# A change to a kernel

A Trainium2 kernel in raw Bass. Each change is traced through the code before it is run; then its result is given, and at the end why.

## The inputs

From the reference program:

~~~python
kernel_name = 'mk_dlrm_tower_d1_rec_r8_99ea77'
~~~

The reference program's inputs, by name, type and shape:

~~~text
r_dense_features: float32 [512, 128]
ids: int32 [512, 26]
tbl_0: float32 [1250, 128]
tbl_1: float32 [12500, 128]
tbl_2: float32 [1000, 128]
tbl_3: float32 [1000, 128]
tbl_4: float32 [1000, 128]
tbl_5: float32 [1250, 128]
tbl_6: float32 [12500, 128]
tbl_7: float32 [125000, 128]
tbl_8: float32 [12500, 128]
tbl_9: float32 [1000, 128]
tbl_10: float32 [1000, 128]
tbl_11: float32 [1250, 128]
tbl_12: float32 [12500, 128]
tbl_13: float32 [12500, 128]
tbl_14: float32 [1250, 128]
tbl_15: float32 [1250, 128]
tbl_16: float32 [1250, 128]
tbl_17: float32 [1000, 128]
tbl_18: float32 [1000, 128]
tbl_19: float32 [1250, 128]
tbl_20: float32 [1000, 128]
tbl_21: float32 [12500, 128]
tbl_22: float32 [1000, 128]
tbl_23: float32 [1250, 128]
tbl_24: float32 [1250, 128]
tbl_25: float32 [1250, 128]
W_top1: float32 [607, 512]
b_top1: float32 [512]
W_top2: float32 [512, 256]
b_top2: float32 [256]
W_top3: float32 [256, 1]
~~~

## The kernel

This version passes the check below.

~~~python
import concourse.bass as bass
from concourse import mybir
from contextlib import ExitStack
P = 128
B, D = 512, 128
TABLES = 26
F = TABLES + 1
TILES = B // P
S, Q = 4, 32
BLOCK = 32
PER_DMA = P // BLOCK
BLOCKS = B // BLOCK
R = P // BLOCK
E = Q // R
ONEHOT = [2, 0, 5, 3, 4, 9, 10, 17, 18, 20, 22]
SHARED = 1
NOH = len(ONEHOT)
ROWS = [1000] + [1250] * 2 + [1000] * 8
GROUPS = [(0,), (1, 2), (3, 4), (5, 6)]
PAIRS_OF_LAST = [(7, 8), (9, 10)]
LAST = PAIRS_OF_LAST[0] + PAIRS_OF_LAST[1]
HALF_B = B // 2
CHUNKS = [8] + [10] * 2 + [8] * 8
LAST_K = [rows - P * (chunks - 1) for rows, chunks in zip(ROWS, CHUNKS)]
MAX_CHUNKS = max(CHUNKS)
EDGE = 96
GROUP_CHUNKS = [CHUNKS[g[0]] for g in GROUPS]
GROUP_START = [sum(GROUP_CHUNKS[:g]) for g in range(len(GROUPS) + 1)]
LAST_CHUNKS = CHUNKS[LAST[0]]
HALF_START = [GROUP_START[-1], GROUP_START[-1] + LAST_CHUNKS]
PIECES = [[(0, 2), (2, 4), (4, 8)]] + [[(0, 5), (5, 10)]] * 2 + [[(0, 8)]] * 8
PIECE_ORDER = [(i, k) for g in GROUPS + PAIRS_OF_LAST for k in range(len(PIECES[g[0]])) for i in g]
OH_BUFS, ID_BUFS = 8, 3
SPREAD = 3
OUT_GROUPS = len(GROUPS)
OUT_TILE = [OUT_GROUPS + 2, OUT_GROUPS + 4, OUT_GROUPS + 5]
RING = 36
RING_AT = []
for chunks in CHUNKS:
    at = RING_AT[-1] + CHUNKS[len(RING_AT) - 1] if RING_AT else 0
    RING_AT.append(at if at + chunks <= RING else 0)
BEFORE = [max((j for j in range(i) if RING_AT[j] < RING_AT[i] + CHUNKS[i] and RING_AT[i] < RING_AT[j] + CHUNKS[j]),
              default=None) for i in range(NOH)]
EDGE_CHUNKS = [RING_AT[i] + CHUNKS[i] - 1 for i in range(NOH)
               if not any(RING_AT[j] <= RING_AT[i] + CHUNKS[i] - 1 < RING_AT[j] + CHUNKS[j] for j in range(i))]
GATHERED = [t for t in range(TABLES) if t not in ONEHOT]
GATHERED.insert(3, ONEHOT[SHARED])
NGA = len(GATHERED)
NWIDE = 4
LOOKUPS = ONEHOT
LAST_SLOT = LAST[0] - 1
IN_SLOTS = ONEHOT[:SHARED] + ONEHOT[SHARED + 1:LAST[0]] + [ONEHOT[pair[j]] for j in range(2) for pair in PAIRS_OF_LAST]
SLOTS = [t + 1 for t in IN_SLOTS] + [0] + [t + 1 for t in GATHERED]
DENSE_SLOT = NOH - 1
DMAS = NGA // PER_DMA - 1
TILE_DMAS = NWIDE + R * DMAS
WIDE_SLOT = DENSE_SLOT + 1
GATHER_SLOT = WIDE_SLOT + NWIDE
SHARED_SLOT = WIDE_SLOT + NWIDE - 1
UNIT_DMAS = [NWIDE, NWIDE, NWIDE - 1, NWIDE - 1]
assert DMAS == NWIDE - 1
ROW_BUFS = 7
FP = 32
G1 = F - 1
PAIRS = F * (F - 1) // 2
PAIR_CHUNKS = 3
PC = PAIRS // PAIR_CHUNKS
H1, H2 = 512, 256
M1, M2 = H1 // P, H2 // P
BANK = 512
PACK = 5
STARTS = range(1, F - 1, PACK)
def rectangle(a):
    return [(f, g) for g in range(a, min(a + PACK, F)) for f in range(a)]
def diagonal(n):
    return [(a + i, a + i + n) for a in STARTS for i in range(PACK - n)]
PACKED = {}
ORDER = []
for part, members in ([(("rectangle", a), rectangle(a)) for a in (*STARTS, F - 1)]
                      + [(("diagonal", n), diagonal(n)) for n in range(1, PACK)]):
    PACKED[part] = len(ORDER)
    ORDER += members
assert len(ORDER) == len(set(ORDER)) == PAIRS
LATE = 14
ACT_CHUNKS = {1: 2, 2: 2, 3: 1}
PACED = 27
UNITS = []
for tile in range(TILES):
    UNITS.append((tile, None, 0, UNIT_DMAS[tile]))
    for r in range(R):
        UNITS.append((tile, r, NWIDE + r * DMAS, DMAS))
tile, r, first, count = UNITS.pop()
UNITS += [(tile, r, first, count - 1), (tile, r, first + count - 1, 1)]
NU = len(UNITS)
def units_for(t, r):
    return NU if (t, r) == (TILES - 1, R - 1) else t * (R + 1) + r + 2
def landed(u):
    return 16 * sum(UNITS[v][3] for v in range(u % ROW_BUFS, u + 1, ROW_BUFS))
def tower(nc, ids_gather, ids_oh, dense, tables, gather_tables, w1_dense, w1_pairs, b1, w2, b2, w3, y):
    f32, f32r, i32 = mybir.dt.float32, mybir.dt.float32r, mybir.dt.int32
    ALU, ACT = mybir.AluOpType, mybir.ActivationFunctionType
    with ExitStack() as ctx:
        def sb(name, shape, dt=f32):
            return ctx.enter_context(nc.sbuf_tensor(name, shape, dt))
        def sem(name):
            return ctx.enter_context(nc.semaphore(name))
        ids_sb = sb("ids_sb", [P, TILES + 1, TILE_DMAS], i32)
        index = sb("index", [P, TILES * TILE_DMAS], i32)
        ids_real = sb("ids_real", [P, B], f32r)
        select = sb("select", [P, SPREAD, P], f32r)
        ids_rep = sb("ids_rep", [P, ID_BUFS, 2, B])
        ids_rows = ids_rep[0:SPREAD, ID_BUFS - 1, 0, :].bitcast(i32)
        dense_sb = sb("dense_sb", [P, TILES, D])
        dense_t = dense_sb.rearrange("d t (s q) -> d t s q", s=S)
        rows = sb("rows", [P, ROW_BUFS, NWIDE, D])
        feat = sb("feat", [P, TILES, Q, S, FP])
        ident = sb("ident", [P, P])
        row_no_i = sb("row_no_i", [P, 2, MAX_CHUNKS], i32)
        row_no = sb("row_no", [P, 2, MAX_CHUNKS])
        minus_row_no = sb("minus_row_no", [P, 2, MAX_CHUNKS])
        raw = sb("raw", [P, RING, D])
        hi = sb("hi", [P, RING, D], f32r)
        lo = sb("lo", [P, RING, D], f32r)
        onehot = sb("onehot", [P, OH_BUFS, 2, B], f32r)
        turned = sb("turned", [P, G1, Q])
        packed = sb("packed", [P, PAIRS])
        pairsT = sb("pairsT", [PC, PAIR_CHUNKS, P])
        w1_dense_sb = sb("w1_dense_sb", [P, 2, H1])
        w1_pairs_sb = sb("w1_pairs_sb", [PC, PAIR_CHUNKS, H1])
        w2_sb = sb("w2_sb", [P, M1, H2])
        w3_sb = sb("w3_sb", [P, M2])
        b1_sb = sb("b1_sb", [P, M1])
        b2_sb = sb("b2_sb", [P, M2])
        h1 = sb("h1", [P, M1, P])
        h2 = sb("h2", [P, M2, P])
        y_sb = ids_rep[0:1, 0, 0, :]
        ps = ctx.enter_context(nc.psum_tensor("ps", [P, 8, BANK], f32))
        ps_unit = [ps[:, 0], ps[:, 1]]
        ps_gram = [ps[:, 6:8], ps[:, 2:4]]
        ps_gram_rows = [banks.rearrange("p k (i f) -> p (k i) f", f=FP) for banks in ps_gram]
        ps_zt = ps[:, 4]
        ps_mlp = ps[:, 5]
        ps_lookup = [ps[:, 2 + 2 * (g % 2):2 + 2 * (g % 2) + len(members)] for g, members in enumerate(GROUPS)]
        ps_last = [[ps[:, 2 + 2 * half + j].rearrange("d (i b) -> d i b", i=2) for j in range(2)] for half in range(2)]
        ps_ids = [ps[:, 6], ps[:, 7], ps[:, 3]]
        ps_dense = ps[:, 6]
        h1_sums = [[(ps_mlp, ps_zt)[m // (M1 // 2)][:, m % (M1 // 2) * P:(m % (M1 // 2) + 1) * P] for m in range(M1)]
                   for t in range(TILES - 1)]
        h1_sums.append([bank[:, 0:P] for bank in (*ps_unit, ps_gram[0][:, 1], ps_gram[0][:, 0])])
        ids_landed, ids_rows_landed, dense_landed = sem("ids_landed"), sem("ids_rows_landed"), sem("dense_landed")
        w1_landed, w23_landed = sem("w1_landed"), sem("w23_landed")
        raw_landed = [[sem(f"raw_landed{i}_{k}") for k in range(len(PIECES[i]))] for i in range(NOH)]
        rows_landed = [sem(f"rows_landed{i}") for i in range(ROW_BUFS)]
        ident_ready, edge_ready = sem("ident_ready"), sem("edge_ready")
        row_no_i_ready, row_no_ready, minus_row_no_ready = (sem("row_no_i_ready"), sem("row_no_ready"),
                                                            sem("minus_row_no_ready"))
        index_ready, dense_weights_ready = sem("index_ready"), sem("dense_weights_ready")
        ids_blank = sem("ids_blank")
        ids_real_ready, select_ready, ids_spread, ids_rep_ready = (sem("ids_real_ready"), sem("select_ready"),
                                                                   sem("ids_spread"), sem("ids_rep_ready"))
        ids_rep_landed = [sem(f"ids_rep_landed{g}") for g in range(len(GROUPS) + len(PAIRS_OF_LAST))]
        hi_ready, lo_ready, onehot_ready, onehot_used = (sem("hi_ready"), sem("lo_ready"), sem("onehot_ready"),
                                                         sem("onehot_used"))
        distance_ready, onehot_a_ready = sem("distance_ready"), sem("onehot_a_ready")
        lookup_out, last_out, pass_done = sem("lookup_out"), sem("last_out"), sem("pass_done")
        dense_done, dense_out = sem("dense_done"), sem("dense_out")
        unit_done, unit_out = sem("unit_done"), sem("unit_out")
        gram_done = sem("gram_done")
        turned_ready, packed_v, packed_a = sem("turned_ready"), sem("packed_v"), sem("packed_a")
        zt_done, zt_out = sem("zt_done"), sem("zt_out")
        h1a_done, h1b_done, h1a_out, h1b_out = sem("h1a_done"), sem("h1b_done"), sem("h1a_out"), sem("h1b_out")
        h2a_done, h2b_done, h2a_out, h2b_out = sem("h2a_done"), sem("h2b_done"), sem("h2a_out"), sem("h2b_out")
        gathers_issued = sem("gathers_issued")
        y_done, y_out, y_stored = sem("y_done"), sem("y_out"), sem("y_stored")
        def slot_of_all_rows(slot, b0, b1):
            return feat[:, :, :, :, slot].rearrange("d t q s -> d (t q s)")[:, b0:b1]
        def slot_pairs(a, b0, b1):
            return feat[:, :, :, :, a:a + 2].rearrange("d t q s i -> d (t q s) i")[:, b0:b1]
        def columns(g):
            return slice(HALF_B if SHARED in GROUPS[g] else 0, len(GROUPS[g]) * B)
        def ids_of(g):
            return ids_rep[:, g % ID_BUFS].rearrange("p i b -> p (i b)")[:, columns(g)]
        def onehot_of(g, j):
            return onehot[:, j % OH_BUFS].rearrange("p i b -> p (i b)")[:, columns(g)]
        def slots_of_last(half, j, b0, b1):
            return slot_pairs(LAST_SLOT + 2 * j, half * HALF_B + b0, half * HALF_B + b1)
        def hi_order(i, k):
            return PIECE_ORDER.index((i, k)) + 1
        def made(g, c):
            starts = GROUP_START[:-1] + HALF_START
            return starts[g] + c + 1 - sum(n for h, n in ACT_CHUNKS.items() if h < g)
        def made_by_act(g, c):
            return sum(n for h, n in ACT_CHUNKS.items() if h <= g) - GROUP_CHUNKS[g] + c + 1
        def all_used(i):
            return GROUP_START[next(g for g, members in enumerate(GROUPS) if i in members) + 1]
        block = ctx.enter_context(nc.Block())
        @block.gpsimd
        def _(pool):
            pool.iota(row_no_i[:, 0, 0:7], pattern=[[1, 7]], base=0, channel_multiplier=7).then_inc(row_no_i_ready, 1)
            pool.iota(row_no_i[:, 0, 7:8], pattern=[[1, 1]], base=7 * P, channel_multiplier=1).then_inc(row_no_i_ready, 1)
            pool.memset(ident[:, :], 0.0).then_inc(ident_ready, 1)
            pool.wait_ge(ident_ready, 1)
            pool.affine_select(out=ident[:, :], in_=ident[:, :], compare_op=ALU.not_equal, fill=1.0, base=0,
                               pattern=[[-1, P]], channel_multiplier=1).then_inc(ident_ready, 1)
            pool.iota(row_no_i[:, 1, 0:9], pattern=[[1, 9]], base=0, channel_multiplier=9).then_inc(row_no_i_ready, 1)
            pool.iota(row_no_i[:, 1, 9:10], pattern=[[1, 1]], base=9 * P, channel_multiplier=1).then_inc(row_no_i_ready, 1)
            pool.wait_ge(index_ready, 1)
            for u, (t, r, first, count) in enumerate(UNITS):
                if u >= ROW_BUFS:
                    pool.wait_ge(unit_done, u - ROW_BUFS + 1)
                for m in range(count):
                    n = t * TILE_DMAS + first + m
                    pool.indirect_dma_start(
                        out=rows[:, u % ROW_BUFS, m, :], out_offset=None, in_=gather_tables,
                        in_offset=bass.IndirectOffsetOnAxis(ap=index[:, n:n + 1], axis=0)
                    ).then_inc(rows_landed[u % ROW_BUFS], 16)
                    if sum(unit[3] for unit in UNITS[:u]) + m < PACED:
                        pool.engine_nop().then_inc(gathers_issued, 1)
        @block.sync
        def _(sp):
            sp.dma_start(ids_sb[:, :, :], ids_gather).then_inc(ids_landed, 16)
            sp.dma_start(ids_rows[:, :], ids_oh[0:SPREAD, :]).then_inc(ids_rows_landed, 16)
            def load_ids(g):
                if g >= ID_BUFS:
                    sp.wait_ge(onehot_ready, made(g - ID_BUFS + 1, -1))
                    if g > ID_BUFS:
                        sp.wait_ge(onehot_a_ready, made_by_act(g - ID_BUFS, GROUP_CHUNKS[g - ID_BUFS] - 1))
                a = (GROUPS + PAIRS_OF_LAST)[g][0]
                sp.dma_start(ids_rep[:, g % ID_BUFS].rearrange("p i b -> p (i b)").bitcast(i32),
                             ids_oh[a:a + 2, :].rearrange("i b -> (i b)").partition_broadcast(P)
                             ).then_inc(ids_rep_landed[g], 16)
            def load_table(i, k):
                a, b = PIECES[i][k]
                n = CHUNKS[i] - 1
                if k == 0 and BEFORE[i] is not None:
                    sp.wait_ge(lo_ready, hi_order(BEFORE[i], len(PIECES[BEFORE[i]]) - 1))
                at = RING_AT[i]
                main = min(b, n)
                sp.dma_start(raw[:, at + a:at + main],
                             tables[LOOKUPS[i]][0:P * n, :].rearrange("(p c) d -> p c d", c=n)[:, a:main]
                             ).then_inc(raw_landed[i][k], 16)
                if b > n:
                    sp.dma_start(raw[0:LAST_K[i], at + n], tables[LOOKUPS[i]][P * n:ROWS[i], :]
                                 ).then_inc(raw_landed[i][k], 16)
            sp.wait_ge(edge_ready, len(EDGE_CHUNKS))
            for k in range(3):
                load_table(0, k)
            for k in range(2):
                load_table(1, k)
                load_table(2, k)
            sp.wait_ge(ids_real_ready, 1)
            load_ids(2)
            load_table(3, 0)
            sp.dma_start(dense_sb[:, :, :], dense.rearrange("(t p) d -> p t d", p=P)).then_inc(dense_landed, 16)
            load_table(4, 0)
            load_ids(3)
            load_table(5, 0)
            load_table(6, 0)
            load_ids(4)
            load_table(7, 0)
            load_table(8, 0)
            load_ids(5)
            load_table(9, 0)
            load_table(10, 0)
            sp.dma_start(w1_dense_sb[:, :, :], w1_dense.rearrange("(k p) n -> p k n", p=P)).then_inc(w1_landed, 16)
            sp.dma_start(w1_pairs_sb[:, :, :], w1_pairs.rearrange("(k p) n -> p k n", p=PC)).then_inc(w1_landed, 16)
            sp.dma_start(b1_sb[:, :], b1).then_inc(w1_landed, 16)
            sp.dma_start(w2_sb[:, :, :], w2.rearrange("(k p) n -> p k n", p=P)).then_inc(w23_landed, 16)
            sp.dma_start(w3_sb[:, :], w3).then_inc(w23_landed, 16)
            sp.dma_start(b2_sb[:, :], b2).then_inc(w23_landed, 16)
            sp.wait_ge(y_out, TILES)
            sp.dma_start(y.rearrange("b o -> o b"), y_sb[:, :]).then_inc(y_stored, 16)
            sp.wait_ge(y_stored, 16)
        @block.scalar
        def _(act):
            def make_select():
                act.wait_ge(ident_ready, 2)
                nc.scalar.activation(select[:, :, :], ident[:, 0:SPREAD].unsqueeze(2).to_broadcast([P, SPREAD, P]),
                                     ACT.Copy).then_inc(select_ready, 1)
            def copy_ids(i):
                act.wait_ge(ids_spread, i + 1)
                nc.scalar.activation(ids_rep[:, (i + 1) // 2, (i + 1) % 2 if i else 0, :], ps_ids[i],
                                     ACT.Copy).then_inc(ids_rep_ready, 1)
            def high_part(i, k=0):
                if k == 0 and BEFORE[i] is not None:
                    act.wait_ge(onehot_used, all_used(BEFORE[i]))
                a, b = PIECES[i][k]
                act.wait_ge(raw_landed[i][k], 32 if b == CHUNKS[i] else 16)
                at = RING_AT[i]
                nc.scalar.activation(hi[:, at + a:at + b], raw[:, at + a:at + b], ACT.Copy).then_inc(hi_ready, 1)
            def lookup_evacuate(g):
                act.wait_ge(onehot_used, GROUP_START[g + 1])
                a = IN_SLOTS.index(ONEHOT[GROUPS[g][-1]]) + 1 - len(GROUPS[g])
                if len(GROUPS[g]) == 1:
                    step = nc.scalar.activation(slot_of_all_rows(a, 0, B), ps_lookup[g][:, 0], ACT.Copy)
                elif SHARED in GROUPS[g]:
                    nc.scalar.activation(slot_of_all_rows(SHARED_SLOT, HALF_B, B), ps_lookup[g][:, 0, HALF_B:B], ACT.Copy)
                    step = nc.scalar.activation(slot_of_all_rows(a + 1, 0, B), ps_lookup[g][:, 1], ACT.Copy)
                else:
                    step = nc.scalar.activation(slot_pairs(a, 0, B), ps_lookup[g].rearrange("d i b -> d b i"), ACT.Copy)
                step.then_inc(lookup_out, 1)
            def act_one_hot(g, c):
                j, kind = GROUP_START[g] + c, 0 if CHUNKS[GROUPS[g][0]] == CHUNKS[0] else 1
                ids, out = ids_of(g), onehot_of(g, j)
                if g >= 2:
                    act.wait_ge(ids_rep_landed[g], 16)
                    ids = ids.bitcast(i32)
                act.wait_ge(onehot_used, j - OH_BUFS + 1)
                nc.scalar.activation(out, ids, ACT.Abs, bias=minus_row_no[:, kind, c:c + 1]).then_inc(distance_ready, 1)
                act.wait_ge(distance_ready, made_by_act(g, c))
                nc.scalar.activation(out, out, ACT.Relu, bias=1.0, scale=-1.0).then_inc(onehot_a_ready, 1)
            def last_evacuate(half, j, b0, b1):
                act.wait_ge(pass_done, half + 1)
                nc.scalar.activation(slots_of_last(half, j, b0, b1),
                                     ps_last[half][j][:, :, b0:b1].rearrange("d i b -> d b i"),
                                     ACT.Copy).then_inc(lookup_out, 1)
            def dense_evacuate():
                act.wait_ge(dense_done, 1)
                nc.scalar.activation(slot_of_all_rows(DENSE_SLOT, 0, B), ps_dense, ACT.Copy).then_inc(dense_out, 1)
                nc.scalar.activation(dense_t[:, :, :, :].rearrange("d t s q -> d t q s"),
                                     ps_dense.rearrange("d (t q s) -> d t q s", t=TILES, s=S), ACT.Copy).then_inc(dense_out, 1)
            def unit_evacuate(u):
                t, r, first, count = UNITS[u]
                act.wait_ge(unit_done, u + 1)
                if r is None:
                    out = feat[:, t, :, :, WIDE_SLOT:WIDE_SLOT + count].rearrange("d q s f -> d (q s) f")
                    step = nc.scalar.activation(out, ps_unit[u % 2][:, 0:count * P].rearrange("d (f b) -> d b f", f=count),
                                                ACT.Copy)
                else:
                    slot = GATHER_SLOT + (first - NWIDE - r * DMAS) * PER_DMA
                    out = (feat[:, t, r * E:(r + 1) * E, :, slot:slot + count * PER_DMA]
                           .rearrange("d e s f -> d (e s) f"))
                    step = nc.scalar.activation(out, ps_unit[u % 2][:, 0:count * P].rearrange("d (f b) -> d b f", b=BLOCK),
                                                ACT.Copy)
                step.then_inc(unit_out, 1)
            def pack_rectangles(starts):
                for a in starts:
                    n = min(PACK, F - a)
                    at = PACKED["rectangle", a]
                    step = nc.scalar.activation(packed[:, at:at + n * a].rearrange("p (g f) -> p g f", f=a),
                                                turned[:, a - 1:a - 1 + n, 0:a], ACT.Copy)
                return step
            def pack_tile(t):
                act.wait_ge(turned_ready, 2 * t + 1)
                if t:
                    act.wait_ge(zt_done, t)
                pack_rectangles([a for a in (*STARTS, F - 1) if a >= LATE])
                act.wait_ge(turned_ready, 2 * t + 2)
                pack_rectangles([a for a in STARTS if a < LATE]).then_inc(packed_a, 1)
            def h1_first_half(t):
                act.wait_ge(h1a_done, t + 1)
                if t == 0:
                    act.wait_ge(w1_landed, 48)
                for m in range(M1 // 2):
                    last = nc.scalar.activation(h1[:, m, :], h1_sums[t][m], ACT.Relu, bias=b1_sb[:, m:m + 1])
                last.then_inc(h1a_out, 1)
            def h2_first_half(t):
                act.wait_ge(h2a_done, t + 1)
                if t == 0:
                    act.wait_ge(w23_landed, 48)
                nc.scalar.activation(h2[:, 0, :], ps_mlp[:, 0:P], ACT.Relu, bias=b2_sb[:, 0:1]).then_inc(h2a_out, 1)
            make_select()
            copy_ids(0)
            high_part(0, 0)
            high_part(0, 1)
            high_part(0, 2)
            copy_ids(1)
            copy_ids(2)
            high_part(1, 0)
            high_part(2, 0)
            high_part(1, 1)
            high_part(2, 1)
            lookup_evacuate(0)
            act.wait_ge(minus_row_no_ready, 1)
            act_one_hot(1, 8)
            high_part(3)
            act_one_hot(1, 9)
            high_part(4)
            unit_evacuate(0)
            unit_evacuate(1)
            high_part(5)
            act_one_hot(2, 6)
            high_part(6)
            act_one_hot(2, 7)
            lookup_evacuate(1)
            unit_evacuate(2)
            high_part(7)
            high_part(8)
            act_one_hot(3, 7)
            lookup_evacuate(2)
            unit_evacuate(3)
            unit_evacuate(4)
            high_part(9)
            high_part(10)
            lookup_evacuate(3)
            dense_evacuate()
            unit_evacuate(5)
            last_evacuate(0, 0, 0, P)
            last_evacuate(0, 1, 0, P)
            unit_evacuate(6)
            last_evacuate(0, 0, P, HALF_B)
            last_evacuate(0, 1, P, HALF_B)
            unit_evacuate(7)
            unit_evacuate(8)
            pack_tile(0)
            unit_evacuate(9)
            last_evacuate(1, 0, 0, HALF_B)
            unit_evacuate(10)
            h1_first_half(0)
            pack_tile(1)
            unit_evacuate(11)
            h2_first_half(0)
            unit_evacuate(12)
            unit_evacuate(13)
            h1_first_half(1)
            unit_evacuate(14)
            h2_first_half(1)
            pack_tile(2)
            unit_evacuate(15)
            unit_evacuate(16)
            h1_first_half(2)
            unit_evacuate(17)
            unit_evacuate(18)
            h2_first_half(2)
            unit_evacuate(19)
            unit_evacuate(20)
            pack_tile(3)
            h1_first_half(3)
            h2_first_half(3)
        @block.vector
        def _(dve):
            def low_part(i, k):
                if k == 0 and BEFORE[i] is not None:
                    dve.wait_ge(onehot_used, all_used(BEFORE[i]))
                dve.wait_ge(hi_ready, hi_order(i, k))
                a, b = RING_AT[i] + PIECES[i][k][0], RING_AT[i] + PIECES[i][k][1]
                nc.vector.tensor_tensor(lo[:, a:b], raw[:, a:b], hi[:, a:b].bitcast(f32),
                                        ALU.subtract).then_inc(lo_ready, 1)
            def one_hots(g, c0, c1):
                ids = ids_of(g)
                if c0 == 0 and g < 2:
                    dve.wait_ge(ids_rep_ready, (1, SPREAD)[g])
                elif c0 == 0:
                    dve.wait_ge(ids_rep_landed[g], 16)
                if g >= 2:
                    ids = ids.bitcast(i32)
                kind = 0 if CHUNKS[GROUPS[g][0]] == CHUNKS[0] else 1
                for c in range(c0, c1):
                    j = GROUP_START[g] + c
                    if j >= OH_BUFS:
                        dve.wait_ge(onehot_used, j - OH_BUFS + 1)
                    nc.vector.tensor_scalar(onehot_of(g, j), ids, row_no[:, kind, c:c + 1], None,
                                            ALU.is_equal).then_inc(onehot_ready, 1)
            def last_one_hots(half, c0, c1):
                if half == 0 and c0 == 0:
                    dve.wait_ge(ids_rep_landed[len(GROUPS)], 16)
                    dve.wait_ge(ids_rep_landed[len(GROUPS) + 1], 16)
                first = len(GROUPS) % ID_BUFS
                ids = ids_rep[:, first:first + 2].rearrange("p g i b -> p (g i) b").bitcast(i32)
                for c in range(c0, c1):
                    j = HALF_START[half] + c
                    if half == 1 and c == LAST_CHUNKS - 1:
                        dve.wait_ge(pass_done, 1)
                    else:
                        dve.wait_ge(onehot_used, j - OH_BUFS + 1)
                    nc.vector.tensor_scalar(onehot[:, j % OH_BUFS].rearrange("p i (k b) -> p (i k) b", k=2),
                                            ids[:, :, half * HALF_B:(half + 1) * HALF_B], row_no[:, 0, c:c + 1], None,
                                            ALU.is_equal).then_inc(onehot_ready, 1)
            def last_evacuate():
                dve.wait_ge(pass_done, 2)
                nc.vector.tensor_copy(slots_of_last(1, 1, 0, HALF_B),
                                      ps_last[1][1].rearrange("d i b -> d b i")).then_inc(last_out, 1)
            def turn(t):
                dve.wait_ge(gram_done, (t + 1) * R)
                if t:
                    dve.wait_ge(packed_a, t)
                    dve.wait_ge(packed_v, t)
                for a, b in ((LATE, F), (1, LATE)):
                    nc.vector.transpose(turned[:, a - 1:b - 1, :], ps_gram_rows[t % 2][:, :, a - 1:b - 1]
                                        .rearrange("p q g -> p g q")).then_inc(turned_ready, 1)
            def pack_diagonals(t):
                dve.wait_ge(turned_ready, 2 * t + 2)
                if t:
                    dve.wait_ge(zt_done, t)
                for n in range(1, PACK):
                    at, k = PACKED["diagonal", n], PACK - n
                    last = nc.vector.tensor_copy(
                        packed[:, at:at + k * len(STARTS)].rearrange("p (k i) -> p k i", i=k),
                        bass.AP(tensor=turned, offset=n * Q + 1,
                                ap=[[G1 * Q, P], [PACK * (Q + 1), len(STARTS)], [Q + 1, k]]))
                last.then_inc(packed_v, 1)
            def zt_evacuate(t):
                dve.wait_ge(zt_done, t + 1)
                for a, b in ((0, 1), (1, PAIR_CHUNKS)):
                    nc.vector.tensor_copy(pairsT[:, a:b, :], ps_zt[0:PC, a * P:b * P]
                                          .rearrange("p (c b) -> p c b", b=P)).then_inc(zt_out, 1)
            def h1_second_half(t):
                for m in range(M1 // 2, M1):
                    dve.wait_ge(h1b_done, t + 1 + (m - M1 // 2 if t == TILES - 1 else 0))
                    nc.vector.tensor_scalar(h1[:, m, :], h1_sums[t][m], b1_sb[:, m:m + 1], 0.0,
                                            ALU.add, ALU.max).then_inc(h1b_out, 1)
            def let_gathers_in(n):
                dve.wait_ge(gathers_issued, n)
            def h2_second_half(t):
                dve.wait_ge(h2b_done, t + 1)
                if t == 0:
                    dve.wait_ge(w23_landed, 48)
                nc.vector.tensor_scalar(h2[:, 1, :], ps_zt[:, 0:P], b2_sb[:, 1:2], 0.0,
                                        ALU.add, ALU.max).then_inc(h2b_out, 1)
            def y_evacuate(t):
                dve.wait_ge(y_done, t + 1)
                nc.vector.tensor_copy(y_sb[0:1, t * P:(t + 1) * P].rearrange("o (q s) -> o s q", s=S),
                                      ps_mlp[0:1, 0:P].rearrange("o (s q) -> o s q", s=S)).then_inc(y_out, 1)
            for at in EDGE_CHUNKS:
                nc.vector.memset(raw[EDGE:P, at, :], 0.0).then_inc(edge_ready, 1)
            nc.vector.memset(ids_real[:, :].bitcast(f32), 0.0).then_inc(ids_blank, 1)
            dve.wait_ge(row_no_i_ready, 4)
            nc.vector.tensor_copy(row_no[:, 0, 0:8], row_no_i[:, 0, 0:8]).then_inc(row_no_ready, 1)
            nc.vector.tensor_copy(row_no[:, 1, :], row_no_i[:, 1, :]).then_inc(row_no_ready, 1)
            dve.wait_ge(ids_landed, 16)
            nc.vector.tensor_tensor(index[:, :].rearrange("p (t m) -> p t m", m=TILE_DMAS), ids_sb[:, 0:TILES, :],
                                    ids_sb[:, TILES:TILES + 1, :].to_broadcast([P, TILES, TILE_DMAS]),
                                    ALU.add).then_inc(index_ready, 1)
            dve.wait_ge(ids_rows_landed, 16)
            dve.wait_ge(ids_blank, 1)
            nc.vector.tensor_copy(ids_real[0:SPREAD, :], ids_rows[:, :]).then_inc(ids_real_ready, 1)
            dve.wait_ge(row_no_ready, 2)
            for kind, chunks in enumerate((CHUNKS[0], MAX_CHUNKS)):
                last = nc.vector.tensor_scalar(minus_row_no[:, kind, 0:chunks], row_no[:, kind, 0:chunks], -1.0, None,
                                               ALU.mult)
            last.then_inc(minus_row_no_ready, 1)
            one_hots(0, 0, 2)
            low_part(0, 0)
            let_gathers_in(1)
            one_hots(0, 2, 4)
            low_part(0, 1)
            let_gathers_in(2)
            one_hots(0, 4, 6)
            low_part(0, 2)
            let_gathers_in(3)
            one_hots(0, 6, 8)
            let_gathers_in(4)
            one_hots(1, 0, 1)
            low_part(1, 0)
            let_gathers_in(5)
            low_part(2, 0)
            one_hots(1, 1, 2)
            let_gathers_in(6)
            one_hots(1, 2, 4)
            let_gathers_in(7)
            one_hots(1, 4, 5)
            low_part(1, 1)
            let_gathers_in(8)
            low_part(2, 1)
            one_hots(1, 5, 6)
            let_gathers_in(9)
            one_hots(1, 6, 8)
            let_gathers_in(10)
            low_part(3, 0)
            let_gathers_in(11)
            one_hots(2, 0, 1)
            low_part(4, 0)
            let_gathers_in(12)
            one_hots(2, 1, 3)
            let_gathers_in(13)
            one_hots(2, 3, 5)
            let_gathers_in(14)
            one_hots(2, 5, 6)
            low_part(5, 0)
            let_gathers_in(15)
            low_part(6, 0)
            let_gathers_in(16)
            one_hots(3, 0, 2)
            let_gathers_in(17)
            one_hots(3, 2, 4)
            let_gathers_in(18)
            one_hots(3, 4, 6)
            let_gathers_in(19)
            one_hots(3, 6, 7)
            low_part(7, 0)
            let_gathers_in(20)
            low_part(8, 0)
            let_gathers_in(21)
            last_one_hots(0, 0, 2)
            let_gathers_in(22)
            last_one_hots(0, 2, 4)
            let_gathers_in(23)
            last_one_hots(0, 4, 6)
            let_gathers_in(24)
            last_one_hots(0, 6, 7)
            low_part(9, 0)
            let_gathers_in(25)
            last_one_hots(0, 7, 8)
            low_part(10, 0)
            let_gathers_in(27)
            last_one_hots(1, 0, 8)
            dve.wait_ge(w1_landed, 48)
            nc.vector.tensor_tensor(w1_dense_sb[:, 0, :], w1_dense_sb[:, 0, :], w1_dense_sb[:, 1, :],
                                    ALU.add).then_inc(dense_weights_ready, 1)
            turn(0)
            pack_diagonals(0)
            last_evacuate()
            zt_evacuate(0)
            turn(1)
            pack_diagonals(1)
            h1_second_half(0)
            h2_second_half(0)
            y_evacuate(0)
            zt_evacuate(1)
            h1_second_half(1)
            turn(2)
            pack_diagonals(2)
            h2_second_half(1)
            y_evacuate(1)
            zt_evacuate(2)
            h1_second_half(2)
            h2_second_half(2)
            turn(3)
            pack_diagonals(3)
            zt_evacuate(3)
            y_evacuate(2)
            h1_second_half(3)
            h2_second_half(3)
            y_evacuate(3)
        @block.tensor
        def _(pe):
            def spread_ids(i):
                nc.tensor.matmul(ps_ids[i], select[:, i, :], ids_real[:, :], start=True, stop=True).then_inc(ids_spread, 1)
            def one_hots_of(g, c):
                if g in ACT_CHUNKS and c >= GROUP_CHUNKS[g] - ACT_CHUNKS[g]:
                    pe.wait_ge(onehot_a_ready, made_by_act(g, c))
                else:
                    pe.wait_ge(onehot_ready, made(g, c))
            def lookup(g, c0, c1):
                if c0 == 0 and g >= 2:
                    pe.wait_ge(lookup_out, g - 1)
                for c in range(c0, c1):
                    one_hots_of(g, c)
                    for j, i in enumerate(GROUPS[g]):
                        k = LAST_K[i] if c == CHUNKS[i] - 1 else P
                        piece = next((n for n, (a, b) in enumerate(PIECES[i]) if a == c), None)
                        b = slice(HALF_B if i == SHARED else 0, B)
                        matrix, out = onehot[0:k, (GROUP_START[g] + c) % OH_BUFS, j, b], ps_lookup[g][:, j, b]
                        if piece is not None:
                            pe.wait_ge(hi_ready, hi_order(i, piece))
                        nc.tensor.matmul(out, hi[0:k, RING_AT[i] + c], matrix, start=(c == 0), stop=False)
                        if piece is not None:
                            pe.wait_ge(lo_ready, hi_order(i, piece))
                        last = nc.tensor.matmul(out, lo[0:k, RING_AT[i] + c], matrix,
                                                start=False, stop=(c == CHUNKS[i] - 1))
                    last.then_inc(onehot_used, 1)
            def last_lookup(half, k, c0, c1):
                if k == 0 and c0 == 0:
                    pe.wait_ge(lookup_out, OUT_GROUPS - 1 + half)
                for c in range(c0, c1):
                    if k == 0:
                        one_hots_of(len(GROUPS) + half, c)
                    matrices = onehot[:, (HALF_START[half] + c) % OH_BUFS].rearrange("p i (k b) -> p (i k) b", k=2)
                    for j, i in enumerate(PAIRS_OF_LAST[k]):
                        rows_of = LAST_K[i] if c == LAST_CHUNKS - 1 else P
                        matrix = matrices[0:rows_of, 2 * k + j]
                        if half == 0 and c == 0:
                            pe.wait_ge(hi_ready, hi_order(i, 0))
                        nc.tensor.matmul(ps_last[half][j][:, k], hi[0:rows_of, RING_AT[i] + c], matrix,
                                         start=(c == 0), stop=False)
                        if half == 0 and c == 0:
                            pe.wait_ge(lo_ready, hi_order(i, 0))
                        last = nc.tensor.matmul(ps_last[half][j][:, k], lo[0:rows_of, RING_AT[i] + c], matrix,
                                                start=False, stop=(c == LAST_CHUNKS - 1))
                    if k == 1:
                        last.then_inc(pass_done if c == LAST_CHUNKS - 1 else onehot_used, 1)
            def dense_transpose():
                pe.wait_ge(dense_landed, 16)
                pe.wait_ge(ids_rep_ready, 1)
                for t in range(TILES):
                    last = nc.tensor.transpose(ps_dense[:, t * P:(t + 1) * P], dense_sb[:, t, :], ident[:, :])
                last.then_inc(dense_done, 1)
            def unit_transpose(u):
                count = UNITS[u][3]
                if u >= 2:
                    pe.wait_ge(unit_out, u - 1)
                pe.wait_ge(rows_landed[u % ROW_BUFS], landed(u))
                for m in range(count):
                    last = nc.tensor.transpose(ps_unit[u % 2][:, m * P:(m + 1) * P], rows[:, u % ROW_BUFS, m, :], ident[:, :])
                last.then_inc(unit_done, 1)
            def gram_products(t, r):
                pe.wait_ge(unit_out, units_for(t, r))
                if t >= 2:
                    pe.wait_ge(turned_ready, 2 * (t - 1))
                for q in range(r * E, (r + 1) * E):
                    for s in range(S):
                        last = nc.tensor.matmul(ps_gram_rows[t % 2][s * Q:s * Q + G1, q, 0:G1], feat[:, t, q, s, 0:G1],
                                                feat[:, t, q, s, 1:F], start=True, stop=True)
                last.then_inc(gram_done, 1)
            def zt_transpose(t):
                pe.wait_ge(packed_v, t + 1)
                pe.wait_ge(packed_a, t + 1)
                if t == 0:
                    pe.wait_ge(lookup_out, OUT_TILE[2])
                else:
                    pe.wait_ge(h2b_out, t)
                for c in range(PAIR_CHUNKS):
                    last = nc.tensor.transpose(ps_zt[0:PC, c * P:(c + 1) * P], packed[:, c * PC:(c + 1) * PC],
                                               ident[:, :])
                last.then_inc(zt_done, 1)
            def layer1_dense(t, m):
                nc.tensor.matmul(h1_sums[t][m], w1_dense_sb[:, 0, m * P:(m + 1) * P],
                                 dense_t[:, t, :, :].rearrange("d s q -> d (s q)"), start=True, stop=False)
            def layer1_pairs(t, m):
                for c in range(PAIR_CHUNKS):
                    if m == 0 and c < 2:
                        pe.wait_ge(zt_out, 2 * t + c + 1)
                    last = nc.tensor.matmul(h1_sums[t][m], w1_pairs_sb[:, c, m * P:(m + 1) * P], pairsT[:, c, :],
                                            start=False, stop=(c == PAIR_CHUNKS - 1))
                return last
            def layer1_first_half(t):
                if t == 0:
                    pe.wait_ge(last_out, 1)
                    pe.wait_ge(dense_weights_ready, 1)
                    pe.wait_ge(w1_landed, 48)
                else:
                    pe.wait_ge(y_out, t)
                for m in range(M1 // 2):
                    layer1_dense(t, m)
                    last = layer1_pairs(t, m)
                last.then_inc(h1a_done, 1)
            def layer1_second_half(t):
                for m in range(M1 // 2, M1):
                    if m == M1 // 2:
                        pe.wait_ge(zt_out, 2 * t + 2)
                    layer1_dense(t, m)
                    last = layer1_pairs(t, m)
                last.then_inc(h1b_done, 1)
            def last_layer1_dense(units):
                pe.wait_ge(unit_out, NU)
                pe.wait_ge(turned_ready, 2 * (TILES - 1))
                for m in units:
                    layer1_dense(TILES - 1, m)
            def last_layer1_pairs():
                for m in range(M1):
                    last = layer1_pairs(TILES - 1, m)
                    if m >= M1 // 2:
                        last.then_inc(h1b_done, 1)
                    elif m == M1 // 2 - 1:
                        last.then_inc(h1a_done, 1)
            def layer2(t, m0=0, m1=M2):
                if t == 0:
                    pe.wait_ge(w23_landed, 48)
                if m0 == 0:
                    pe.wait_ge(h1a_out, t + 1)
                    if t == TILES - 1:
                        pe.wait_ge(y_out, t)
                for m in range(m0, m1):
                    for c in range(M1):
                        if m == 0 and c >= M1 // 2:
                            pe.wait_ge(h1b_out, t * M1 // 2 + c - M1 // 2 + 1)
                        last = nc.tensor.matmul((ps_mlp, ps_zt)[m][:, 0:P], w2_sb[:, c, m * P:(m + 1) * P],
                                                h1[:, c, :], start=(c == 0), stop=(c == M1 - 1))
                    last.then_inc((h2a_done, h2b_done)[m], 1)
            def layer3(t):
                for c in range(M2):
                    pe.wait_ge((h2a_out, h2b_out)[c], t + 1)
                    last = nc.tensor.matmul(ps_mlp[0:1, 0:P], w3_sb[:, c:c + 1], h2[:, c, :],
                                            start=(c == 0), stop=(c == M2 - 1))
                last.then_inc(y_done, 1)
            def warm_up(n):
                for k in range(n):
                    nc.tensor.matmul(ps[:, 2, 0:P], ident[:, :], ident[:, :], start=True, stop=True)
            pe.wait_ge(ident_ready, 2)
            warm_up(3)
            pe.wait_ge(ids_real_ready, 1)
            pe.wait_ge(select_ready, 1)
            for i in range(SPREAD):
                spread_ids(i)
            warm_up(2)
            lookup(0, 0, 8)
            lookup(1, 0, 5)
            unit_transpose(0)
            lookup(1, 5, 10)
            unit_transpose(1)
            lookup(2, 0, 8)
            unit_transpose(2)
            lookup(3, 0, 4)
            dense_transpose()
            unit_transpose(3)
            lookup(3, 4, 8)
            unit_transpose(4)
            last_lookup(0, 0, 0, 8)
            unit_transpose(5)
            last_lookup(0, 1, 0, 8)
            unit_transpose(6)
            last_lookup(1, 0, 0, 2)
            pe.wait_ge(dense_out, 2)
            pe.wait_ge(lookup_out, OUT_TILE[0])
            gram_products(0, 0)
            gram_products(0, 1)
            last_lookup(1, 0, 2, 6)
            gram_products(0, 2)
            gram_products(0, 3)
            last_lookup(1, 0, 6, 8)
            unit_transpose(7)
            last_lookup(1, 1, 0, 2)
            pe.wait_ge(lookup_out, OUT_TILE[1])
            unit_transpose(8)
            last_lookup(1, 1, 2, 4)
            gram_products(1, 0)
            gram_products(1, 1)
            last_lookup(1, 1, 4, 6)
            unit_transpose(9)
            last_lookup(1, 1, 6, 8)
            unit_transpose(10)
            gram_products(1, 2)
            gram_products(1, 3)
            zt_transpose(0)
            layer1_first_half(0)
            layer1_second_half(0)
            unit_transpose(11)
            layer2(0)
            gram_products(2, 0)
            unit_transpose(12)
            layer3(0)
            zt_transpose(1)
            gram_products(2, 1)
            unit_transpose(13)
            layer1_first_half(1)
            layer1_second_half(1)
            unit_transpose(14)
            gram_products(2, 2)
            layer2(1, 0, 1)
            gram_products(2, 3)
            layer2(1, 1, 2)
            layer3(1)
            unit_transpose(15)
            zt_transpose(2)
            unit_transpose(16)
            layer1_first_half(2)
            unit_transpose(17)
            gram_products(3, 0)
            layer1_second_half(2)
            unit_transpose(18)
            gram_products(3, 1)
            layer2(2, 0, 1)
            unit_transpose(19)
            unit_transpose(20)
            gram_products(3, 2)
            layer2(2, 1, 2)
            gram_products(3, 3)
            last_layer1_dense(range(M1))
            zt_transpose(3)
            layer3(2)
            last_layer1_pairs()
            layer2(3)
            layer3(3)
def kernel(**inputs):
    import numpy as _np
    import concourse.bacc as _bacc
    from concourse import mybir as _mybir
    from concourse.bass_utils import run_bass_kernel_spmd as _run
    nc = _bacc.Bacc("TRN2", target_bir_lowering=False, num_devices=1)
    ids = _np.asarray(inputs["ids"])
    w1 = _np.asarray(inputs["W_top1"])
    reference_pair = {}
    for f in range(F):
        for g in range(f + 1, F):
            reference_pair[f, g] = len(reference_pair)
    order = [D + reference_pair[min(SLOTS[f], SLOTS[g]), max(SLOTS[f], SLOTS[g])] for f, g in ORDER]
    by_tile = ids[:, GATHERED].reshape(TILES, P, NGA)
    wide = by_tile[:, :, :NWIDE].transpose(1, 0, 2)
    blocks = (by_tile[:, :, NWIDE:].reshape(TILES, R, BLOCK, DMAS, PER_DMA).transpose(4, 2, 0, 1, 3)
              .reshape(P, TILES, R * DMAS))
    starts = _np.cumsum([0] + [inputs[f"tbl_{i}"].shape[0] for i in GATHERED[:-1]]).astype(_np.int32)
    starts_wide = _np.tile(starts[:NWIDE], (P, 1))
    starts_blocks = _np.tile(_np.repeat(starts[NWIDE:].reshape(DMAS, PER_DMA).T, BLOCK, axis=0), (1, R))
    laid = {
        "ids_gather": _np.concatenate([
            _np.concatenate([wide, blocks], axis=2),
            _np.concatenate([starts_wide, starts_blocks], axis=1)[:, None, :]], axis=1),
        "gather_tables": _np.concatenate([_np.asarray(inputs[f"tbl_{i}"]) for i in GATHERED], axis=0),
        "ids_oh": ids[:, LOOKUPS].T,
        "dense": inputs["r_dense_features"],
        **{f"tbl_{i}": inputs[f"tbl_{i}"] for i in LOOKUPS},
        "w1_dense": _np.concatenate([w1[0:D], w1[D + PAIRS:]], axis=0),
        "w1_pairs": w1[order],
        "b1": _np.asarray(inputs["b_top1"]).reshape(M1, P).T,
        "w2": inputs["W_top2"],
        "b2": _np.asarray(inputs["b_top2"]).reshape(M2, P).T,
        "w3": _np.asarray(inputs["W_top3"]).reshape(M2, P).T,
    }
    arrays, args = {}, {}
    for name, a in laid.items():
        a = _np.ascontiguousarray(a)
        arrays[f"in_{name}"] = a
        args[name] = nc.dram_tensor(f"in_{name}", a.shape, _mybir.dt.from_np(a.dtype), kind="ExternalInput").ap()
    args["tables"] = {i: args.pop(f"tbl_{i}") for i in LOOKUPS}
    out = nc.dram_tensor("y", (B, 1), _mybir.dt.float32, kind="ExternalOutput").ap()
    tower(nc, y=out, **args)
    r = _run(nc, [arrays], core_ids=[0])
    return r.results[0]["y"]
~~~

## The check

Each version is built for the chip and then run in the instruction-level simulator with its race detector on. The run must end, and the outputs must be finite and agree with the reference within bounds. A version can fail by a data race, a semaphore race, a deadlock, NaN or inf, wrong values, a read of memory that it has not written, or a refusal by the build. The simulator fills memory that was never written with NaN and refuses most reads of bytes that still belong to an earlier tile.

## Change 1, to the kernel above

~~~diff
--- before.py
+++ after.py
@@ -28,7 +28,7 @@
 GROUP_START = [sum(GROUP_CHUNKS[:g]) for g in range(len(GROUPS) + 1)]
 LAST_CHUNKS = CHUNKS[LAST[0]]
 HALF_START = [GROUP_START[-1], GROUP_START[-1] + LAST_CHUNKS]
-PIECES = [[(0, 2), (2, 4), (4, 8)]] + [[(0, 5), (5, 10)]] * 2 + [[(0, 8)]] * 8
+PIECES = [[(0, 2), (2, 4), (4, 8)]] + [[(0, 2), (2, 6), (6, 10)]] * 2 + [[(0, 8)]] * 8
 PIECE_ORDER = [(i, k) for g in GROUPS + PAIRS_OF_LAST for k in range(len(PIECES[g[0]])) for i in g]
 OH_BUFS, ID_BUFS = 8, 3
 SPREAD = 3
@@ -82,7 +82,7 @@
     ORDER += members
 assert len(ORDER) == len(set(ORDER)) == PAIRS
 LATE = 14
-ACT_CHUNKS = {1: 2, 2: 2, 3: 1}
+ACT_CHUNKS = {0: 1, 1: 2, 2: 2, 3: 1}
 PACED = 27
 UNITS = []
 for tile in range(TILES):
@@ -219,11 +219,10 @@
         @block.sync
         def _(sp):
             sp.dma_start(ids_sb[:, :, :], ids_gather).then_inc(ids_landed, 16)
-            sp.dma_start(ids_rows[:, :], ids_oh[0:SPREAD, :]).then_inc(ids_rows_landed, 16)
             def load_ids(g):
                 if g >= ID_BUFS:
                     sp.wait_ge(onehot_ready, made(g - ID_BUFS + 1, -1))
-                    if g > ID_BUFS:
+                    if g - ID_BUFS in ACT_CHUNKS:
                         sp.wait_ge(onehot_a_ready, made_by_act(g - ID_BUFS, GROUP_CHUNKS[g - ID_BUFS] - 1))
                 a = (GROUPS + PAIRS_OF_LAST)[g][0]
                 sp.dma_start(ids_rep[:, g % ID_BUFS].rearrange("p i b -> p (i b)").bitcast(i32),
@@ -245,7 +244,7 @@
             sp.wait_ge(edge_ready, len(EDGE_CHUNKS))
             for k in range(3):
                 load_table(0, k)
-            for k in range(2):
+            for k in range(3):
                 load_table(1, k)
                 load_table(2, k)
             sp.wait_ge(ids_real_ready, 1)
@@ -302,10 +301,13 @@
             def act_one_hot(g, c):
                 j, kind = GROUP_START[g] + c, 0 if CHUNKS[GROUPS[g][0]] == CHUNKS[0] else 1
                 ids, out = ids_of(g), onehot_of(g, j)
+                if g < 2:
+                    act.wait_ge(ids_rep_ready, (1, SPREAD)[g])
                 if g >= 2:
                     act.wait_ge(ids_rep_landed[g], 16)
                     ids = ids.bitcast(i32)
-                act.wait_ge(onehot_used, j - OH_BUFS + 1)
+                if j >= OH_BUFS:
+                    act.wait_ge(onehot_used, j - OH_BUFS + 1)
                 nc.scalar.activation(out, ids, ACT.Abs, bias=minus_row_no[:, kind, c:c + 1]).then_inc(distance_ready, 1)
                 act.wait_ge(distance_ready, made_by_act(g, c))
                 nc.scalar.activation(out, out, ACT.Relu, bias=1.0, scale=-1.0).then_inc(onehot_a_ready, 1)
@@ -359,6 +361,7 @@
                 if t == 0:
                     act.wait_ge(w23_landed, 48)
                 nc.scalar.activation(h2[:, 0, :], ps_mlp[:, 0:P], ACT.Relu, bias=b2_sb[:, 0:1]).then_inc(h2a_out, 1)
+            nc.scalar.dma_start(ids_rows[:, :], ids_oh[0:SPREAD, :]).then_inc(ids_rows_landed, 16)
             make_select()
             copy_ids(0)
             high_part(0, 0)
@@ -368,10 +371,13 @@
             copy_ids(2)
             high_part(1, 0)
             high_part(2, 0)
+            act.wait_ge(minus_row_no_ready, 1)
+            act_one_hot(0, 7)
             high_part(1, 1)
             high_part(2, 1)
+            high_part(1, 2)
+            high_part(2, 2)
             lookup_evacuate(0)
-            act.wait_ge(minus_row_no_ready, 1)
             act_one_hot(1, 8)
             high_part(3)
             act_one_hot(1, 9)
@@ -538,22 +544,24 @@
             one_hots(0, 4, 6)
             low_part(0, 2)
             let_gathers_in(3)
-            one_hots(0, 6, 8)
+            one_hots(0, 6, 7)
             let_gathers_in(4)
+            low_part(1, 0)
             one_hots(1, 0, 1)
-            low_part(1, 0)
+            low_part(2, 0)
             let_gathers_in(5)
-            low_part(2, 0)
             one_hots(1, 1, 2)
+            low_part(1, 1)
             let_gathers_in(6)
+            low_part(2, 1)
             one_hots(1, 2, 4)
-            let_gathers_in(7)
+            let_gathers_in(8)
             one_hots(1, 4, 5)
-            low_part(1, 1)
-            let_gathers_in(8)
-            low_part(2, 1)
+            low_part(1, 2)
+            let_gathers_in(9)
+            low_part(2, 2)
             one_hots(1, 5, 6)
-            let_gathers_in(9)
+            let_gathers_in(10)
             one_hots(1, 6, 8)
             let_gathers_in(10)
             low_part(3, 0)
~~~

### Trace

1. Hunks, in order.
 - `PIECES`: tables 1 and 2 go from two pieces to (0,2), (2,6), (6,10). This touches `raw_landed`, `hi_order`, `hi_ready`, `lo_ready`.
 - `ACT_CHUNKS` gains `0: 1`, which moves `made`, `made_by_act` and `one_hots_of`.
 - sync: the `ids_rows` DMA is removed; `load_ids` tests `g - ID_BUFS in ACT_CHUNKS`; the piece loop for tables 1 and 2 becomes `range(3)`.
 - `act_one_hot`: new wait on `ids_rep_ready` for g < 2; the `onehot_used` wait only for j >= 8.
 - scalar: the `ids_rows` DMA is added at the head; `act_one_hot(0, 7)` and the third high parts are added; the `minus_row_no_ready` wait moves earlier.
 - vector: chunk 7 of group 0 is dropped, low parts and one-hots are reordered, the pacing counts change.

2. Piece numbering. `PIECE_ORDER` gives (0,0..2)=1..3, (1,0)=4, (2,0)=5, (1,1)=6, (2,1)=7, (1,2)=8, (2,2)=9, (3,0)=10, (4,0)=11. ACT issues high parts 0,0; 0,1; 0,2; 1,0; 2,0; 1,1; 2,1; 1,2; 2,2; 3; 4, which is that order. The vector queue issues 0,0; 0,1; 0,2; 1,0; 2,0; 1,1; 2,1; 1,2; 2,2; 3; 4. So the k-th increment of both `hi_ready` and `lo_ready` is piece k.

3. Do the loads cover all pieces with the counts awaited? For (1,2): a=6, b=10, n=9, main=9. One DMA fills chunks 6..8 and a second fills chunk 9, rows 0..97, each adding 16. `high_part` waits for 32 because `b == CHUNKS[i]`. For (1,1): b=6, one DMA, wait 16. Partitions 98..127 of chunk 9 come from the memset of `raw[EDGE:P, at, :]`, and `edge_ready` precedes the loads. No unwritten byte is read there.

4. Does PE wait at each new piece? `piece` is found where `a == c`: c=0, 2, 6 for tables 1 and 2. At c=6 it waits hi 8, lo 8, then hi 9, lo 9; chunks 7..9 follow within those pieces. Covered.

5. Ring reuse. `RING_AT` = 0, 8, 18, 28, 0, 8, 16, 24, 0, 8, 16. `load_table(4)` waits `lo_ready` 3, table 5 waits 8, table 6 waits 9 (tables 1 and 2 both finished), table 7 waits 10. The last index `len(PIECES[...]) - 1` is now 2, so the waits follow the new third pieces. Each low part itself waits on its high part, so ACT's reads of `raw` are ordered too.

6. One-hot counts. `GROUP_START` = 0, 8, 18, 26, 34. The vector queue makes 7 in group 0 (c=0..6, values 1..7). `made(1,0)` = 8+1-1 = 8, `made(1,7)` = 15, `made(2,0)` = 18+1-3 = 16, `made(3,0)` = 26+1-5 = 22, `made(4,0)` = 34+1-6 = 29. Vector counts: 7, +8=15, +6=21, +7=28, then 29. Equal. ACT: `made_by_act(0,7)` = 1-8+8 = 1; (1,8)=2; (1,9)=3; (2,6)=4; (2,7)=5; (3,7)=6, in issue order; `distance_ready` follows the same numbers.

7. Buffer 7 of `onehot`. `act_one_hot(0,7)` has j=7, so it is the first writer and needs no release. The vector queue no longer writes it for group 0. PE at (0,7) takes the branch `c >= 8 - 1` and waits `onehot_a_ready` 1. The next writer is j=15 in `one_hots(1, 6, 8)`, waiting `onehot_used` 8, which PE raises after reading buffer 7. The ACT write, PE read and next write form a chain.

8. Inputs of that new activation. `ids_of(0)` is `ids_rep[:, 0]`, columns 0:512, written by `copy_ids(0)`; `ids_rep_ready` >= 1 orders it on completion. The values are fp32 ids, so no bitcast is due. The bias column is `minus_row_no[:, 0, 7:8]`; kind 0 is written for 8 columns, and `last.then_inc` comes on the later op of the strict-FIFO vector engine. `act_one_hot(1,8)` waits 3, meaning all of `copy_ids`. The result is 1 where id equals the row number and 0 otherwise, since distances are integers. Operands are SBUF, as for the other groups.

9. Could `load_ids(3)` overwrite `ids_rep[:, 0]` before ACT reads it? It waits `onehot_ready` `made(1,-1)` = 7 (the vector's last read of group 0) and, as 0 is in `ACT_CHUNKS`, `onehot_a_ready` 1. The Relu that raises it follows the Abs that read the ids. `load_ids(4)` waits 15 and 3, `load_ids(5)` 21 and 5. All readers are released.

10. The moved `ids_rows` DMA. It lands in `ids_rep[0:3, 2, 0]`; the vector copy waits `ids_rows_landed` 16, then raises `ids_real_ready`, which sync awaits before `load_ids(2)` rewrites that slot. The Trainium skill's DMA page makes ACT an HWDGE issuer and the full 16 mean landed data. The int32-to-int32 transfer needs no cast, so the queue is legal. No other queue touches the slot earlier.

11. Is there a cycle at the start? PE `spread_ids` needs `ids_real_ready` and `select_ready`; neither needs ACT past `make_select`. ACT reaches the `minus_row_no_ready` wait after high (2,0), and the vector queue raises it before `one_hots(0, 0, 2)`, needing only landed ids and iotas. Then high (1,1), (2,1), (1,2), (2,2) need only loads that sync issues before its `ids_real_ready` wait.

12. Vector progress: low (1,0) needs hi 4; `one_hots(1,0,1)` needs ids 3 and used 1; low (1,1) needs hi 6; `one_hots(1,2,4)` needs used 3, 4; low (1,2) needs hi 8, issued by ACT before `lookup_evacuate(0)`; c=5 needs used 6; c=6, 7 need used 7, 8. Used 8 needs `onehot_a_ready` 1, issued by ACT before all of these high parts. PE has lo 3 by then. No loop.

13. ACT next: `lookup_evacuate(0)` needs used 8; `act_one_hot(1,8)` needs used 9, that is PE (1,0) with `onehot_ready` 8, lo 4 and 5. `act_one_hot(1,9)` needs used 10, with `onehot_ready` 9 from `one_hots(1,1,2)`. low (3,0) needs hi 10 from `high_part(3)`, between the two. `unit_evacuate(0)` needs PE past c=4, `made(1,4)` = 12, which the vector queue gives without ACT's later work.

14. Pacing: counts 5, 6, 8, 9, 10, 10 belong to units 0..2 (4+3+3 gathers), below `ROW_BUFS`, so pool waits only on `index_ready`. The repeated 10 passes at once. Later counts are unchanged.

15. Sync: `load_ids(4)` needs a count 3, and ACT reaches (1,9) after `high_part(3)`, whose load came before. `load_ids(5)` needs 5, after `high_part(5)` and `(6)`, both loaded already.

16. PSUM: `copy_ids` reads banks 6, 7, 3; `lookup(0)` uses bank 2, `lookup(1)` banks 4 and 5; `lookup(2)` still waits `lookup_out` 1, behind `copy_ids(2)` in ACT order. Nothing new meets in a bank.

17. Weighing: no fault was found. The riskiest new access is ACT's read of `ids_rep[:, 0]` against the reload in `load_ids(3)`, closed by `if g - ID_BUFS in ACT_CHUNKS:` with its wait for 1. The forecast is a pass.

Verdict before the run: it passes the check (chance of passing: 93 in 100).

### Result

The version passed the check. It also gave the right result on a Trainium2 chip.

## Why change 1 passed

A near version failed with a data race:

~~~text
RaceCondition: Single-core race (core 0)
READ(ids_rep) without proper synchronization with prior op WRITE(ids_rep) which is Activation instruction #3, but this READ is only synchronized with Activation instructions through #2.
Prior Instruction I-355 : ACT Activation wait:S[ids_spread]>=1 out=[dt.float32@ids_rep_set:[[3072, 128], [1, 512]]] in=[dt.float32@ps_set+3072:[[4096, 128], [1, 512]], 0, 1, 0] func=ActivationFunctionType.Copy  update:S[ids_rep_ready]++1
[cut]
~~~

From that version to this one:

~~~diff
--- before.py
+++ after.py
@@ -302,4 +302,6 @@
                 j, kind = GROUP_START[g] + c, 0 if CHUNKS[GROUPS[g][0]] == CHUNKS[0] else 1
                 ids, out = ids_of(g), onehot_of(g, j)
+                if g < 2:
+                    act.wait_ge(ids_rep_ready, (1, SPREAD)[g])
                 if g >= 2:
                     act.wait_ge(ids_rep_landed[g], 16)
~~~

The easiest place to break was the new `act_one_hot(0, 7)`. Its Abs reads `ids_rep[:, 0]`, which `copy_ids(0)` wrote earlier on the same ACT queue. Queue order alone does not show that the write has finished. `act.wait_ge(ids_rep_ready, (1, SPREAD)[g])` does, by waiting for the increment on that write.

The near version lacked only this wait. The message names the prior write I-355, an ACT Copy from `ps_set+3072`. That offset is bank 6 (6 × 512), which is `ps_ids[0]`, so the write is `copy_ids(0)`. The reader's line is cut; it is likely the Abs of `act_one_hot(0, 7)`, since the added wait guards that read. The rule comes from the message: a read must be synchronized with the prior write, even on one engine.

The passing kernel had no such wait in `act_one_hot`. Its first call, (1, 8), followed `lookup_evacuate(0)` and waited for `onehot_used` 9. PE raises that only after vector one-hots that had waited for `ids_rep_ready` 3. Chunk (0, 7) has j = 7, takes no `onehot_used` wait and runs earlier, so that chain is absent.

The reload of the slot is held by `if g - ID_BUFS in ACT_CHUNKS:`. The near version on a chip: not run.

The trace in hindsight. Step 8 decided it: "`ids_rep_ready` >= 1 orders it on completion". Step 17 instead ranked the reload in `load_ids(3)` as riskiest; that access is soundly closed, but the near run shows that the same-queue read was the exposed one. Step 12 is false in "issued by ACT before all of these high parts": `high_part(1, 0)` and `high_part(2, 0)` (hi 4 and 5) precede `act_one_hot(0, 7)`; of the high parts of tables 1 and 2, only hi 6 to 9 follow it. The absence of a cycle stands, since those two need only landed loads. The recounted semaphore values, ring positions and pacing sums of the other steps agree with the code. No step rested on left-out lines. The pass settles the doubts about deadlock and the reordered pieces for this run.

To carry over. When a one-hot chunk is moved earlier onto the engine that also wrote its ids, check for a semaphore wait on that write's own increment, and whether the waits that later chunks inherited through other engines still apply to the new first chunk.
